# A change to a kernel

A Trainium2 kernel in Tile for eight cores. Each change is traced through the code before it is run; then its result is given, and at the end why.

## The inputs

From the reference program:

~~~python
kernel_name = 'mk_adj_preln_d1_adj_r2_e1ec0a'
_drawn_inputs = setup_float32
def setup_float32(seed: int=0):
    np.random.seed(seed)
    _w = jnp.asarray
    def _rec_inputs():
        import jax
        import jax.numpy as jnp
        _gk = jax.random.key(0)
        x = -0.0002928 + 1 * jax.random.normal(jax.random.fold_in(_gk, 1), (2048, 256), jnp.float32)
        _a = jax.random.bernoulli(jax.random.fold_in(_gk, 2), 0.00390625, (2048, 2048))
        _a = jnp.logical_or(_a, jnp.swapaxes(_a, -1, -2))
        _a = jnp.logical_or(_a, jnp.eye(2048, dtype=bool))
        _af = _a.astype(jnp.float32)
        adj = _af
        return (x, adj)
    x, adj = _rec_inputs()
    def _L0_gnn_setup():
        import jax, jax.numpy as jnp
        import numpy as np
        N = 4096
        D = 256
        L = 2
        NEG_SLOPE = 0.01
        def _gat_layer(x, W, adj):
            proj = x @ W
            Wh, Ws = jnp.split(proj, 2, axis=-1)
            scores = Wh @ Ws.T
            a = jax.nn.softmax(scores, axis=-1) * adj
            out = a @ Wh
            out = out + x
            return jax.nn.leaky_relu(out, NEG_SLOPE)
        key = jax.random.key(0)
        k1, k2, k3 = jax.random.split(key, 3)
        inputs = jax.random.normal(k1, (N, D), dtype=jnp.float32)
        adj = jax.random.randint(k2, (N, N), 0, 2).astype(jnp.float32)
        W_stack = jax.random.normal(k3, (L, D, 2 * D), dtype=jnp.float32) * (1.0 / np.sqrt(D))
        return {'inputs': inputs, 'adj': adj, 'W_stack': W_stack}
    _L0_gnn_all = _L0_gnn_setup()
    _L0_gnn_in = {k: v for k, v in _L0_gnn_all.items() if k in ('W_stack',)}
    del _L0_gnn_all
    return {'x': x, 'adj': adj, 'L0_gnn_W_stack': _L0_gnn_in['W_stack']}
def setup_float32(seed=0):
    import zlib
    import numpy as np
    out = dict(_drawn_inputs(seed))
    spreads = {}
    factors = {}
    for name, (base, spread) in spreads.items():
        noise = np.random.default_rng([zlib.crc32(name.encode()), seed]).standard_normal(out[name].shape)
        drawn = base * np.exp(spread * noise) if base else spread * noise
        out[name] = jnp.asarray(drawn.astype(out[name].dtype))
    for name, factor in factors.items():
        out[name] = (out[name] * factor).astype(out[name].dtype)
    return out
def setup_inputs():
    return {k: jnp.asarray(v).astype(jnp.bfloat16) for k, v in setup_float32(0).items()}
~~~

## The kernel

This version passes the check below.

~~~python
import concourse.bass as bass
from concourse import mybir
from concourse.masks import make_identity
ALU = mybir.AluOpType
ACTF = mybir.ActivationFunctionType
AX = mybir.AxisListType.X
BF = mybir.dt.bfloat16
F32 = mybir.dt.float32
NC = 8
D = 256
N = 2048
EPS = 1e-5
def input_shard_spec():
    rows = (("core_a", "core_b", "hbm"), None)
    return {"x": rows, "adj": rows}
def kernel(tc, ins, outs):
    nc = tc.nc
    x, adj, w = ins["x"], ins["adj"], ins["L0_gnn_W_stack"]
    out = outs[0]
    v, act, pe, gp = nc.vector, nc.scalar, nc.tensor, nc.gpsimd
    with (
        tc.sbuf_pool(name="const", bufs=1) as cp,
        tc.sbuf_pool(name="work", bufs=3) as wp,
        tc.sbuf_pool(name="small", bufs=4) as sp,
        tc.psum_pool(name="ps", bufs=2) as pp,
    ):
        ident = cp.tile([128, 128], BF, name="ident")
        warm = cp.tile([128, 512], BF, name="warm")
        epsb = cp.tile([128, 1], F32, name="epsb")
        x_sb = cp.tile([128, 2, D], BF, name="x_sb")
        w_sb = cp.tile([128, 2, 2, 512], BF, name="w_sb")
        adj_sb = cp.tile([128, 2, N], BF, name="adj_sb")
        adjT = [[cp.tile([128, 8, 128], BF, name=f"adjT{i}{p}") for p in range(2)] for i in range(2)]
        hT_send = [[cp.tile([128, 2 * 128], BF, name=f"hTs{l}{t}") for t in range(2)] for l in range(2)]
        hT_all = [[cp.tile([128, 8, 2 * 128], BF, name=f"hTa{l}{t}") for t in range(2)] for l in range(2)]
        v_send = [[cp.tile([128, D], BF, name=f"vs{l}{t}") for t in range(2)] for l in range(2)]
        v_all = [[cp.tile([128, 8, D], BF, name=f"va{l}{t}") for t in range(2)] for l in range(2)]
        gT = [[cp.tile([128, 2, 128], BF, name=f"gT{l}{t}") for t in range(2)] for l in range(2)]
        h_nat = [[cp.tile([128, D], BF, name=f"h{l}{t}") for t in range(2)] for l in range(2)]
        y_send = [cp.tile([128, D], BF, name=f"ys{t}") for t in range(2)]
        y_all = [cp.tile([128, 8, D], BF, name=f"ya{t}") for t in range(2)]
        a_sb = [cp.tile([128, 2, D], BF, name=f"a{l}") for l in range(2)]
        shared = [t[:] for l in range(2) for t in hT_all[l] + v_all[l]] + [t[:] for t in y_all]
        xv = x.rearrange("(t p) d -> p t d", p=128)
        nc.sync.dma_start(out=x_sb[:, 0, :], in_=xv[:, 0, :])
        act.dma_start(out=x_sb[:, 1, :], in_=xv[:, 1, :])
        wv = w.rearrange("l (k p) e -> p l k e", p=128)
        nc.sync.dma_start(out=w_sb[:, 0], in_=wv[:, 0])
        act.dma_start(out=adj_sb[:, 0, :], in_=adj[0:128, :])
        nc.sync.dma_start(out=w_sb[:, 1], in_=wv[:, 1])
        nc.sync.dma_start(out=adj_sb[:, 1, :], in_=adj[128:256, :])
        v.memset(warm[:], 0.0)
        v.memset(epsb[:], EPS)
        make_identity(nc, ident[:])
        act.preload_act_table_set("natural_log_exp_and_others")
        def pt(shape, dt, tag, name):
            return pp.tile(shape, dt, tag=tag, name=name)
        with tc.collective(replica_groups=[list(range(NC))], shared_outs=shared, sems=10) as cc:
            sems = list(cc.sems)
            def bcast(dst, src):
                s = sems.pop(0)
                inc = cc.remote_dma_broadcast_einops(
                    dst[:], src[:], remote_sem=s, repeat="R p f -> S p R f")
                cc.wait_inc(s, inc, acquire=[dst[:]])
            wps = pt([128, 512], F32, "t", "wps")
            for _ in range(8):
                pe.matmul(wps[:], warm[:, 0:128], warm[:], start=True, stop=True)
            for t in range(2):
                st = sp.tile([128, 6], F32, name="st")
                mv = sp.tile([128, 2], F32, name="mv")
                rs = sp.tile([128, 1], F32, name="rs")
                hp = wp.tile([128, D], BF, name="hp")
                v.bn_stats(st[:], x_sb[:, t, :])
                v.bn_aggr(mv[:], st[:])
                act.activation(rs[:], mv[:, 1:2], ACTF.Ln, bias=epsb[:])
                act.activation(rs[:], rs[:], ACTF.Exp, scale=-0.5)
                v.tensor_scalar(hp[:], x_sb[:, t, :], mv[:, 0:1], rs[:], ALU.subtract, ALU.mult)
                tp = pt([128, 2, 128], BF, "t", "tp")
                for k in range(2):
                    pe.transpose(tp[:, k, :], hp[:, k * 128:(k + 1) * 128], ident[:])
                v.tensor_scalar(hT_send[0][t][:], tp[:].rearrange("p a b -> p (a b)"), 0.0, None, ALU.max)
                bcast(hT_all[0][t], hT_send[0][t])
                gp.tensor_scalar(h_nat[0][t][:], hp[:], 0.0, None, ALU.max)
            def score_weights(l):
                wt = pt([128, 4, D], BF, "t", "wt")
                wT = wp.tile([128, 4, D], BF, name="wT")
                for half in range(2):
                    for ec in range(2):
                        for dc in range(2):
                            pe.transpose(
                                wt[:, half * 2 + ec, dc * 128:(dc + 1) * 128],
                                w_sb[:, l, dc, half * 256 + ec * 128: half * 256 + ec * 128 + 128], ident[:])
                act.copy(wT[:], wt[:])
                ap_ = pt([128, 2, D], F32, "z", "ap_")
                for dc in range(2):
                    for ec in range(2):
                        pe.matmul(ap_[:, dc, :], wT[:, ec, dc * 128:(dc + 1) * 128], wT[:, 2 + ec, :],
                                  start=(ec == 0), stop=(ec == 1))
                act.copy(a_sb[l][:], ap_[:])
            def project(l, t):
                hT = hT_send[l][t]
                g = pt([128, 2, 128], F32, "z", "g")
                for dc in range(2):
                    for k in range(2):
                        pe.matmul(g[:, dc, :], a_sb[l][:, k, dc * 128:(dc + 1) * 128],
                                  hT[:, k * 128:(k + 1) * 128], start=(k == 0), stop=(k == 1))
                act.copy(gT[l][t][:], g[:])
                vp = pt([128, D], F32, "z", "vp")
                for k in range(2):
                    pe.matmul(vp[:], hT[:, k * 128:(k + 1) * 128], w_sb[:, l, k, 0:256],
                              start=(k == 0), stop=(k == 1))
                act.copy(v_send[l][t][:], vp[:])
                bcast(v_all[l][t], v_send[l][t])
            score_weights(0)
            for t in range(2):
                project(0, t)
            adj_v = adj_sb[:].rearrange("p i (r q j) -> p i q r j", r=8, q=2)
            for i in range(2):
                for p in range(2):
                    at = pt([128, 8, 128], BF, "t", "at")
                    for r in range(8):
                        pe.transpose(at[:, r, :], adj_v[:, i, p, r, :], ident[:])
                    act.copy(adjT[i][p][:], at[:])
            score_weights(1)
            def make_state(i):
                return dict(
                    nm=sp.tile([128, 2], F32, name="nm"),
                    rr=sp.tile([128, 2], F32, name="rr"),
                    z=[None, None], i=i)
            def block(l, st, p):
                i = st["i"]
                s_ps = pt([128, 8, 128], F32, "s", "s_ps")
                for half in range(2):
                    for k in range(2):
                        pe.matmul(
                            s_ps[:, half * 4:half * 4 + 4, :],
                            gT[l][i][:, k, :],
                            hT_all[l][p][:, half * 4:half * 4 + 4, k * 128:(k + 1) * 128],
                            start=(k == 0), stop=(k == 1))
                v.tensor_reduce(st["nm"][:, p:p + 1], s_ps[:].rearrange("p a b -> p (a b)"), AX, ALU.max, negate=True)
                e = wp.tile([128, 8, 128], BF, name="e")
                act.activation(e[:], s_ps[:], ACTF.Exp, bias=st["nm"][:, p:p + 1],
                               accum_out=st["rr"][:, p:p + 1])
                et = pt([128, 8, 128], BF, "t", "et")
                for r in range(8):
                    pe.transpose(et[:, r, :], e[:, r, :], ident[:])
                ptm = wp.tile([128, 8, 128], BF, name="ptm")
                v.tensor_tensor(ptm[:], et[:], adjT[i][p][:], ALU.mult)
                z = pt([128, D], F32, "z", "z")
                for r in range(8):
                    pe.matmul(z[:], ptm[:, r, :], v_all[l][p][:, r, :], start=(r == 0), stop=(r == 7))
                st["z"][p] = z
                if p == 0:
                    za = wp.tile([128, D], F32, name="za")
                    act.copy(za[:], z[:])
                    st["z"][0] = za
            def finish(l, st):
                i = st["i"]
                nm, rr = st["nm"], st["rr"]
                m = sp.tile([128, 1], F32, name="m")
                f = sp.tile([128, 2], F32, name="f")
                fr = sp.tile([128, 2], F32, name="fr")
                r = sp.tile([128, 1], F32, name="r")
                c = sp.tile([128, 2], F32, name="c")
                v.tensor_tensor(m[:], nm[:, 0:1], nm[:, 1:2], ALU.min)
                act.activation(f[:], nm[:], ACTF.Exp, bias=m[:], scale=-1.0)
                v.tensor_tensor_reduce(fr[:], f[:], rr[:], 1.0, 0.0, ALU.mult, ALU.add, r[:])
                v.reciprocal(r[:], r[:])
                v.tensor_scalar(c[:], f[:], r[:], None, ALU.mult)
                t1 = wp.tile([128, D], F32, name="t1")
                t2 = wp.tile([128, D], F32, name="t2")
                v.scalar_tensor_tensor(t1[:], st["z"][0][:], c[:, 0:1], h_nat[l][i][:], ALU.mult, ALU.add)
                v.scalar_tensor_tensor(t2[:], st["z"][1][:], c[:, 1:2], t1[:], ALU.mult, ALU.add)
                if l == 0:
                    v.scalar_tensor_tensor(h_nat[1][i][:], t2[:], 0.01, t2[:], ALU.mult, ALU.max)
                    tp = pt([128, 2, 128], BF, "t", "tp")
                    for k in range(2):
                        pe.transpose(tp[:, k, :], h_nat[1][i][:, k * 128:(k + 1) * 128], ident[:])
                    v.tensor_copy(hT_send[1][i][:], tp[:].rearrange("p a b -> p (a b)"))
                    bcast(hT_all[1][i], hT_send[1][i])
                    project(1, i)
                else:
                    lk = wp.tile([128, D], F32, name="lk")
                    v.scalar_tensor_tensor(lk[:], t2[:], 0.01, t2[:], ALU.mult, ALU.max)
                    v.tensor_tensor(y_send[i][:], lk[:], x_sb[:, i, :], ALU.add)
                    bcast(y_all[i], y_send[i])
                    ov = out.rearrange("(r t p) d -> p t r d", r=8, t=2)
                    nc.sync.dma_start(out=ov[:, i], in_=y_all[i][:])
            s0, s1 = make_state(0), make_state(1)
            block(0, s0, 0)
            block(0, s0, 1)
            block(0, s1, 0)
            finish(0, s0)
            block(0, s1, 1)
            finish(0, s1)
            s0, s1 = make_state(0), make_state(1)
            block(1, s0, 0)
            block(1, s1, 0)
            block(1, s0, 1)
            block(1, s1, 1)
            finish(1, s0)
            finish(1, s1)
~~~

## The check

Each version is built for the chip and then run in the instruction-level simulator with its race detector on. The run must end, and the outputs must be finite and agree with the reference within bounds. A version can fail by a data race, a semaphore race, a deadlock, NaN or inf, wrong values, a read of memory that it has not written, or a refusal by the build. The simulator fills memory that was never written with NaN and refuses most reads of bytes that still belong to an earlier tile. Tile gives a tile its slot at its first write; tiles of one tag take their slots in the order in which the code first writes them, while other ready work may be reordered; a deadlock over slots is found when the kernel is built.

## Change 1, to the kernel above

~~~diff
--- before.py
+++ after.py
@@ -6,10 +6,20 @@
 AX = mybir.AxisListType.X
 BF = mybir.dt.bfloat16
 F32 = mybir.dt.float32
+ET = mybir.EngineType
 NC = 8
 D = 256
 N = 2048
 EPS = 1e-5
+ORDER_0 = """
+S a  MX a  EX a  S b  MX b  EX b
+AT 00  AT 01  SW 1
+T a  MK a  S c  T b  MK b  FA a  PV a  T1 a  MX c  EX c  PV b  T2 a  AT 10
+S d  HT a  T c  G a  MX d  EX d  MK c  AT 11  PV c  FA c  T1 c
+T d  MK d  S e  PV d  MX e  T2 c  EX e  HT c  G c  S f  MX f  EX f
+T e  MK e  PV e  ZA e  S g  T f  MK f  PV f  ZA f  MX g  EX g  S h  MX h  EX h
+T g  MK g  FA e  T1 e  PV g  T h  MK h  T2 e  FA f  T1 f  PV h  T2 f
+"""
 def input_shard_spec():
     rows = (("core_a", "core_b", "hbm"), None)
     return {"x": rows, "adj": rows}
@@ -18,18 +28,22 @@
     x, adj, w = ins["x"], ins["adj"], ins["L0_gnn_W_stack"]
     out = outs[0]
     v, act, pe, gp = nc.vector, nc.scalar, nc.tensor, nc.gpsimd
+    def after(inst, earlier):
+        tc.add_manual_dep(inst.ins, earlier.ins.name,
+                          mybir.DependencyInfo(mybir.DependencyClass.Sync, mybir.DependencyReason.DATA),
+                          reason="exchange first")
     with (
         tc.sbuf_pool(name="const", bufs=1) as cp,
-        tc.sbuf_pool(name="work", bufs=3) as wp,
-        tc.sbuf_pool(name="small", bufs=4) as sp,
+        tc.sbuf_pool(name="work", bufs=4) as wp,
+        tc.sbuf_pool(name="small", bufs=8) as sp,
         tc.psum_pool(name="ps", bufs=2) as pp,
     ):
         ident = cp.tile([128, 128], BF, name="ident")
         warm = cp.tile([128, 512], BF, name="warm")
         epsb = cp.tile([128, 1], F32, name="epsb")
         x_sb = cp.tile([128, 2, D], BF, name="x_sb")
-        w_sb = cp.tile([128, 2, 2, 512], BF, name="w_sb")
-        adj_sb = cp.tile([128, 2, N], BF, name="adj_sb")
+        w_sb = [cp.tile([128, 2, 512], BF, name=f"w_sb{l}") for l in range(2)]
+        adj_sb = [cp.tile([128, N], BF, name=f"adj_sb{i}") for i in range(2)]
         adjT = [[cp.tile([128, 8, 128], BF, name=f"adjT{i}{p}") for p in range(2)] for i in range(2)]
         hT_send = [[cp.tile([128, 2 * 128], BF, name=f"hTs{l}{t}") for t in range(2)] for l in range(2)]
         hT_all = [[cp.tile([128, 8, 2 * 128], BF, name=f"hTa{l}{t}") for t in range(2)] for l in range(2)]
@@ -39,164 +53,211 @@
         h_nat = [[cp.tile([128, D], BF, name=f"h{l}{t}") for t in range(2)] for l in range(2)]
         y_send = [cp.tile([128, D], BF, name=f"ys{t}") for t in range(2)]
         y_all = [cp.tile([128, 8, D], BF, name=f"ya{t}") for t in range(2)]
-        a_sb = [cp.tile([128, 2, D], BF, name=f"a{l}") for l in range(2)]
+        w2T = cp.tile([128, 2, D], BF, name="w2T")
+        wT = cp.tile([128, 4, D], BF, name="wT")
+        a_sb = cp.tile([128, 2, D], BF, name="a_sb")
         shared = [t[:] for l in range(2) for t in hT_all[l] + v_all[l]] + [t[:] for t in y_all]
         xv = x.rearrange("(t p) d -> p t d", p=128)
-        nc.sync.dma_start(out=x_sb[:, 0, :], in_=xv[:, 0, :])
-        act.dma_start(out=x_sb[:, 1, :], in_=xv[:, 1, :])
         wv = w.rearrange("l (k p) e -> p l k e", p=128)
-        nc.sync.dma_start(out=w_sb[:, 0], in_=wv[:, 0])
-        act.dma_start(out=adj_sb[:, 0, :], in_=adj[0:128, :])
-        nc.sync.dma_start(out=w_sb[:, 1], in_=wv[:, 1])
-        nc.sync.dma_start(out=adj_sb[:, 1, :], in_=adj[128:256, :])
+        nc.sync.dma_start(out=x_sb[:], in_=xv)
+        act.dma_start(out=w_sb[0][:], in_=wv[:, 0])
+        nc.sync.dma_start(out=adj_sb[0][:], in_=adj[0:128, :])
+        nc.sync.dma_start(out=w_sb[1][:], in_=wv[:, 1])
+        adj1_load = nc.sync.dma_start(out=adj_sb[1][:], in_=adj[128:256, :])
         v.memset(warm[:], 0.0)
         v.memset(epsb[:], EPS)
         make_identity(nc, ident[:])
         act.preload_act_table_set("natural_log_exp_and_others")
         def pt(shape, dt, tag, name):
             return pp.tile(shape, dt, tag=tag, name=name)
-        with tc.collective(replica_groups=[list(range(NC))], shared_outs=shared, sems=10) as cc:
+        with (
+            tc.collective(replica_groups=[list(range(NC))], shared_outs=shared, sems=10) as cc,
+            tc.manual_schedule(engines={ET.PE, ET.Activation, ET.DVE}),
+        ):
             sems = list(cc.sems)
             def bcast(dst, src):
                 s = sems.pop(0)
                 inc = cc.remote_dma_broadcast_einops(
                     dst[:], src[:], remote_sem=s, repeat="R p f -> S p R f")
                 cc.wait_inc(s, inc, acquire=[dst[:]])
-            wps = pt([128, 512], F32, "t", "wps")
-            for _ in range(8):
-                pe.matmul(wps[:], warm[:, 0:128], warm[:], start=True, stop=True)
-            for t in range(2):
-                st = sp.tile([128, 6], F32, name="st")
-                mv = sp.tile([128, 2], F32, name="mv")
-                rs = sp.tile([128, 1], F32, name="rs")
-                hp = wp.tile([128, D], BF, name="hp")
-                v.bn_stats(st[:], x_sb[:, t, :])
-                v.bn_aggr(mv[:], st[:])
-                act.activation(rs[:], mv[:, 1:2], ACTF.Ln, bias=epsb[:])
-                act.activation(rs[:], rs[:], ACTF.Exp, scale=-0.5)
-                v.tensor_scalar(hp[:], x_sb[:, t, :], mv[:, 0:1], rs[:], ALU.subtract, ALU.mult)
+            wps = pt([128, 512], F32, "z", "wps")
+            def fill(n):
+                for _ in range(n):
+                    pe.matmul(wps[:], warm[:, 0:128], warm[:], start=True, stop=True)
+            fill(6)
+            st = sp.tile([128, 2, 6], F32, name="st")
+            mv = sp.tile([128, 2, 2], F32, name="mv")
+            rs = sp.tile([128, 2], F32, name="rs")
+            hp = [wp.tile([128, D], BF, name="hp") for _ in range(2)]
+            for t in range(2):
+                v.bn_stats(st[:, t, :], x_sb[:, t, :])
+            for t in range(2):
+                v.bn_aggr(mv[:, t, :], st[:, t, :])
+            act.activation(rs[:], mv[:, :, 1], ACTF.Ln, bias=epsb[:])
+            act.activation(rs[:], rs[:], ACTF.Exp, scale=-0.5)
+            wt = pt([128, 2, D], BF, "t", "wt")
+            for ec in range(2):
+                for dc in range(2):
+                    pe.transpose(wt[:, ec, dc * 128:(dc + 1) * 128],
+                                 w_sb[0][:, dc, 256 + ec * 128: 384 + ec * 128], ident[:])
+            act.copy(w2T[:], wt[:])
+            for t in range(2):
+                v.tensor_scalar(hp[t][:], x_sb[:, t, :], mv[:, t, 0:1], rs[:, t:t + 1], ALU.subtract, ALU.mult)
+            whT = [wp.tile([128, 2, 128], BF, name="whT") for _ in range(2)]
+            tps = []
+            for t in range(2):
                 tp = pt([128, 2, 128], BF, "t", "tp")
                 for k in range(2):
-                    pe.transpose(tp[:, k, :], hp[:, k * 128:(k + 1) * 128], ident[:])
+                    pe.transpose(tp[:, k, :], hp[t][:, k * 128:(k + 1) * 128], ident[:])
                 v.tensor_scalar(hT_send[0][t][:], tp[:].rearrange("p a b -> p (a b)"), 0.0, None, ALU.max)
                 bcast(hT_all[0][t], hT_send[0][t])
-                gp.tensor_scalar(h_nat[0][t][:], hp[:], 0.0, None, ALU.max)
-            def score_weights(l):
+            for t in range(2):
+                hT = hT_send[0][t]
+                wh = pt([128, 2, 128], F32, "s", "wh")
+                for ec in range(2):
+                    for k in range(2):
+                        pe.matmul(wh[:, ec, :], w_sb[0][:, k, ec * 128:(ec + 1) * 128],
+                                  hT[:, k * 128:(k + 1) * 128], start=(k == 0), stop=(k == 1))
+                act.copy(whT[t][:], wh[:])
+            for t in range(2):
+                hT = hT_send[0][t]
+                vp = pt([128, D], F32, "t", "vp")
+                for k in range(2):
+                    pe.matmul(vp[:], hT[:, k * 128:(k + 1) * 128], w_sb[0][:, k, 0:256],
+                              start=(k == 0), stop=(k == 1))
+                g = pt([128, 2, 128], F32, "s", "g")
+                for dc in range(2):
+                    for k in range(2):
+                        pe.matmul(g[:, dc, :], w2T[:, k, dc * 128:(dc + 1) * 128],
+                                  whT[t][:, k, :], start=(k == 0), stop=(k == 1))
+                act.copy(gT[0][t][:], g[:])
+                last = v.tensor_copy(v_send[0][t][:], vp[:])
+                bcast(v_all[0][t], v_send[0][t])
+            after(adj1_load, last)
+            for t in range(2):
+                v.tensor_scalar(h_nat[0][t][:], hp[t][:], 0.0, None, ALU.max)
+            blocks = {}
+            rows = {}
+            for n, (l, i, p) in dict(
+                a=(0, 0, 0), b=(0, 0, 1), c=(0, 1, 0), d=(0, 1, 1),
+                e=(1, 0, 0), f=(1, 1, 0), g=(1, 0, 1), h=(1, 1, 1),
+            ).items():
+                if (l, i) not in rows:
+                    rows[l, i] = dict(
+                        nm=sp.tile([128, 2], F32, name="nm"), rr=sp.tile([128, 2], F32, name="rr"), z=[None, None])
+                blocks[n] = (l, i, p, rows[l, i], {})
+            def S(n):
+                l, i, p, row, b = blocks[n]
+                b["s"] = pt([128, 8, 128], F32, "s", "s_ps")
+                for half in range(2):
+                    for k in range(2):
+                        pe.matmul(b["s"][:, half * 4:half * 4 + 4, :], gT[l][i][:, k, :],
+                                  hT_all[l][p][:, half * 4:half * 4 + 4, k * 128:(k + 1) * 128],
+                                  start=(k == 0), stop=(k == 1))
+            def MX(n):
+                l, i, p, row, b = blocks[n]
+                v.tensor_reduce(row["nm"][:, p:p + 1], b["s"][:].rearrange("p a b -> p (a b)"),
+                                AX, ALU.max, negate=True)
+            def EX(n):
+                l, i, p, row, b = blocks[n]
+                b["e"] = wp.tile([128, 8, 128], BF, name="e")
+                act.activation(b["e"][:], b["s"][:], ACTF.Exp, bias=row["nm"][:, p:p + 1],
+                               accum_out=row["rr"][:, p:p + 1])
+            def T(n):
+                l, i, p, row, b = blocks[n]
+                b["et"] = pt([128, 8, 128], BF, "t", "et")
+                for r in range(8):
+                    pe.transpose(b["et"][:, r, :], b["e"][:, r, :], ident[:])
+            def MK(n):
+                l, i, p, row, b = blocks[n]
+                b["pt"] = wp.tile([128, 8, 128], BF, name="ptm")
+                v.tensor_tensor(b["pt"][:], b["et"][:], adjT[i][p][:], ALU.mult)
+            def PV(n):
+                l, i, p, row, b = blocks[n]
+                z = pt([128, D], F32, "z", "z")
+                for r in range(8):
+                    pe.matmul(z[:], b["pt"][:, r, :], v_all[l][p][:, r, :], start=(r == 0), stop=(r == 7))
+                row["z"][p] = z
+            def ZA(n):
+                l, i, p, row, b = blocks[n]
+                za = wp.tile([128, D], F32, name="za")
+                act.copy(za[:], row["z"][p][:])
+                row["z"][p] = za
+            def FA(n):
+                l, i, p, row, b = blocks[n]
+                nm, rr = row["nm"], row["rr"]
+                m = sp.tile([128, 1], F32, name="m")
+                f = sp.tile([128, 2], F32, name="f")
+                fr = sp.tile([128, 2], F32, name="fr")
+                r = sp.tile([128, 1], F32, name="r")
+                c = row["c"] = sp.tile([128, 2], F32, name="c")
+                v.tensor_tensor(m[:], nm[:, 0:1], nm[:, 1:2], ALU.min)
+                act.activation(f[:], nm[:], ACTF.Exp, bias=m[:], scale=-1.0)
+                v.tensor_tensor_reduce(fr[:], f[:], rr[:], 1.0, 0.0, ALU.mult, ALU.add, r[:])
+                v.reciprocal(r[:], r[:])
+                v.tensor_scalar(c[:], f[:], r[:], None, ALU.mult)
+            def T1(n):
+                l, i, p, row, b = blocks[n]
+                t1 = row["t1"] = wp.tile([128, D], F32, name="t1")
+                v.scalar_tensor_tensor(t1[:], row["z"][0][:], row["c"][:, 0:1], h_nat[l][i][:], ALU.mult, ALU.add)
+            def T2(n):
+                l, i, p, row, b = blocks[n]
+                t2 = wp.tile([128, D], F32, name="t2")
+                v.scalar_tensor_tensor(t2[:], row["z"][1][:], row["c"][:, 1:2], row["t1"][:], ALU.mult, ALU.add)
+                if l == 0:
+                    v.scalar_tensor_tensor(h_nat[1][i][:], t2[:], 0.01, t2[:], ALU.mult, ALU.max)
+                    return
+                lk = wp.tile([128, D], F32, name="lk")
+                v.scalar_tensor_tensor(lk[:], t2[:], 0.01, t2[:], ALU.mult, ALU.max)
+                v.tensor_tensor(y_send[i][:], lk[:], x_sb[:, i, :], ALU.add)
+                bcast(y_all[i], y_send[i])
+                ov = out.rearrange("(r t p) d -> p t r d", r=8, t=2)
+                nc.sync.dma_start(out=ov[:, i], in_=y_all[i][:])
+            def HT(n):
+                l, i, p, row, b = blocks[n]
+                tp = pt([128, 2, 128], BF, "t", "tp")
+                for k in range(2):
+                    pe.transpose(tp[:, k, :], h_nat[1][i][:, k * 128:(k + 1) * 128], ident[:])
+                act.copy(hT_send[1][i][:], tp[:].rearrange("p a b -> p (a b)"))
+                bcast(hT_all[1][i], hT_send[1][i])
+            def G(n):
+                l, i, p, row, b = blocks[n]
+                hT = hT_send[1][i]
+                g = pt([128, 2, 128], F32, "z", "g")
+                for dc in range(2):
+                    for k in range(2):
+                        pe.matmul(g[:, dc, :], a_sb[:, k, dc * 128:(dc + 1) * 128],
+                                  hT[:, k * 128:(k + 1) * 128], start=(k == 0), stop=(k == 1))
+                act.copy(gT[1][i][:], g[:])
+                vp = pt([128, D], F32, "z", "vp")
+                for k in range(2):
+                    pe.matmul(vp[:], hT[:, k * 128:(k + 1) * 128], w_sb[1][:, k, 0:256],
+                              start=(k == 0), stop=(k == 1))
+                act.copy(v_send[1][i][:], vp[:])
+                bcast(v_all[1][i], v_send[1][i])
+            def AT(n):
+                i, p = int(n[0]), int(n[1])
+                adj_v = adj_sb[i][:].rearrange("p (r q j) -> p q r j", r=8, q=2)
+                at = pt([128, 8, 128], BF, "t", "at")
+                for r in range(8):
+                    pe.transpose(at[:, r, :], adj_v[:, p, r, :], ident[:])
+                act.copy(adjT[i][p][:], at[:])
+            def SW(n):
                 wt = pt([128, 4, D], BF, "t", "wt")
-                wT = wp.tile([128, 4, D], BF, name="wT")
                 for half in range(2):
                     for ec in range(2):
                         for dc in range(2):
                             pe.transpose(
                                 wt[:, half * 2 + ec, dc * 128:(dc + 1) * 128],
-                                w_sb[:, l, dc, half * 256 + ec * 128: half * 256 + ec * 128 + 128], ident[:])
+                                w_sb[1][:, dc, half * 256 + ec * 128: half * 256 + ec * 128 + 128], ident[:])
                 act.copy(wT[:], wt[:])
                 ap_ = pt([128, 2, D], F32, "z", "ap_")
                 for dc in range(2):
                     for ec in range(2):
                         pe.matmul(ap_[:, dc, :], wT[:, ec, dc * 128:(dc + 1) * 128], wT[:, 2 + ec, :],
                                   start=(ec == 0), stop=(ec == 1))
-                act.copy(a_sb[l][:], ap_[:])
-            def project(l, t):
-                hT = hT_send[l][t]
-                g = pt([128, 2, 128], F32, "z", "g")
-                for dc in range(2):
-                    for k in range(2):
-                        pe.matmul(g[:, dc, :], a_sb[l][:, k, dc * 128:(dc + 1) * 128],
-                                  hT[:, k * 128:(k + 1) * 128], start=(k == 0), stop=(k == 1))
-                act.copy(gT[l][t][:], g[:])
-                vp = pt([128, D], F32, "z", "vp")
-                for k in range(2):
-                    pe.matmul(vp[:], hT[:, k * 128:(k + 1) * 128], w_sb[:, l, k, 0:256],
-                              start=(k == 0), stop=(k == 1))
-                act.copy(v_send[l][t][:], vp[:])
-                bcast(v_all[l][t], v_send[l][t])
-            score_weights(0)
-            for t in range(2):
-                project(0, t)
-            adj_v = adj_sb[:].rearrange("p i (r q j) -> p i q r j", r=8, q=2)
-            for i in range(2):
-                for p in range(2):
-                    at = pt([128, 8, 128], BF, "t", "at")
-                    for r in range(8):
-                        pe.transpose(at[:, r, :], adj_v[:, i, p, r, :], ident[:])
-                    act.copy(adjT[i][p][:], at[:])
-            score_weights(1)
-            def make_state(i):
-                return dict(
-                    nm=sp.tile([128, 2], F32, name="nm"),
-                    rr=sp.tile([128, 2], F32, name="rr"),
-                    z=[None, None], i=i)
-            def block(l, st, p):
-                i = st["i"]
-                s_ps = pt([128, 8, 128], F32, "s", "s_ps")
-                for half in range(2):
-                    for k in range(2):
-                        pe.matmul(
-                            s_ps[:, half * 4:half * 4 + 4, :],
-                            gT[l][i][:, k, :],
-                            hT_all[l][p][:, half * 4:half * 4 + 4, k * 128:(k + 1) * 128],
-                            start=(k == 0), stop=(k == 1))
-                v.tensor_reduce(st["nm"][:, p:p + 1], s_ps[:].rearrange("p a b -> p (a b)"), AX, ALU.max, negate=True)
-                e = wp.tile([128, 8, 128], BF, name="e")
-                act.activation(e[:], s_ps[:], ACTF.Exp, bias=st["nm"][:, p:p + 1],
-                               accum_out=st["rr"][:, p:p + 1])
-                et = pt([128, 8, 128], BF, "t", "et")
-                for r in range(8):
-                    pe.transpose(et[:, r, :], e[:, r, :], ident[:])
-                ptm = wp.tile([128, 8, 128], BF, name="ptm")
-                v.tensor_tensor(ptm[:], et[:], adjT[i][p][:], ALU.mult)
-                z = pt([128, D], F32, "z", "z")
-                for r in range(8):
-                    pe.matmul(z[:], ptm[:, r, :], v_all[l][p][:, r, :], start=(r == 0), stop=(r == 7))
-                st["z"][p] = z
-                if p == 0:
-                    za = wp.tile([128, D], F32, name="za")
-                    act.copy(za[:], z[:])
-                    st["z"][0] = za
-            def finish(l, st):
-                i = st["i"]
-                nm, rr = st["nm"], st["rr"]
-                m = sp.tile([128, 1], F32, name="m")
-                f = sp.tile([128, 2], F32, name="f")
-                fr = sp.tile([128, 2], F32, name="fr")
-                r = sp.tile([128, 1], F32, name="r")
-                c = sp.tile([128, 2], F32, name="c")
-                v.tensor_tensor(m[:], nm[:, 0:1], nm[:, 1:2], ALU.min)
-                act.activation(f[:], nm[:], ACTF.Exp, bias=m[:], scale=-1.0)
-                v.tensor_tensor_reduce(fr[:], f[:], rr[:], 1.0, 0.0, ALU.mult, ALU.add, r[:])
-                v.reciprocal(r[:], r[:])
-                v.tensor_scalar(c[:], f[:], r[:], None, ALU.mult)
-                t1 = wp.tile([128, D], F32, name="t1")
-                t2 = wp.tile([128, D], F32, name="t2")
-                v.scalar_tensor_tensor(t1[:], st["z"][0][:], c[:, 0:1], h_nat[l][i][:], ALU.mult, ALU.add)
-                v.scalar_tensor_tensor(t2[:], st["z"][1][:], c[:, 1:2], t1[:], ALU.mult, ALU.add)
-                if l == 0:
-                    v.scalar_tensor_tensor(h_nat[1][i][:], t2[:], 0.01, t2[:], ALU.mult, ALU.max)
-                    tp = pt([128, 2, 128], BF, "t", "tp")
-                    for k in range(2):
-                        pe.transpose(tp[:, k, :], h_nat[1][i][:, k * 128:(k + 1) * 128], ident[:])
-                    v.tensor_copy(hT_send[1][i][:], tp[:].rearrange("p a b -> p (a b)"))
-                    bcast(hT_all[1][i], hT_send[1][i])
-                    project(1, i)
-                else:
-                    lk = wp.tile([128, D], F32, name="lk")
-                    v.scalar_tensor_tensor(lk[:], t2[:], 0.01, t2[:], ALU.mult, ALU.max)
-                    v.tensor_tensor(y_send[i][:], lk[:], x_sb[:, i, :], ALU.add)
-                    bcast(y_all[i], y_send[i])
-                    ov = out.rearrange("(r t p) d -> p t r d", r=8, t=2)
-                    nc.sync.dma_start(out=ov[:, i], in_=y_all[i][:])
-            s0, s1 = make_state(0), make_state(1)
-            block(0, s0, 0)
-            block(0, s0, 1)
-            block(0, s1, 0)
-            finish(0, s0)
-            block(0, s1, 1)
-            finish(0, s1)
-            s0, s1 = make_state(0), make_state(1)
-            block(1, s0, 0)
-            block(1, s1, 0)
-            block(1, s0, 1)
-            block(1, s1, 1)
-            finish(1, s0)
-            finish(1, s1)
+                act.copy(a_sb[:], ap_[:])
+            steps = dict(S=S, MX=MX, EX=EX, T=T, MK=MK, PV=PV, ZA=ZA, FA=FA, T1=T1, T2=T2, HT=HT, G=G, AT=AT, SW=SW)
+            words = ORDER_0.split()
+            for step, n in zip(words[0::2], words[1::2]):
+                steps[step](n)
~~~

### Trace

1. The diff in order.
- `ET` and `ORDER_0` are added.
- `after` adds a manual dependency.
- `work` goes to 4 buffers and `small` to 8.
- `w_sb` and `adj_sb` split into two tiles each. `w2T` and one `wT` become constants, and one `a_sb` takes the place of two.
- The x load becomes one DMA and `w_sb[0]` moves to the scalar queue. `adj1_load` is kept for `after`.
- `tc.manual_schedule` is opened over PE, Activation and DVE.
- `wps` moves to tag `z`.
- The prologue batches the norm for both row tiles. It builds layer 0's `gT` through `whT` and `w2T`, and `vp` uses tag `t`.
- `h_nat[0]` moves from GpSimd to DVE.
- `block` and `finish` become steps issued in the order of `ORDER_0`.

2. PSUM space. Tag `s` is largest at `[128, 8, 128]` F32 = 4096 bytes, two banks, so two slots take 4 banks. Tag `t` is largest at 2048 bytes (`et`, `at`, and SW's `wt` with 4·256·2), so two slots take 2 banks. Tag `z` is largest at `wps` and `ap_`, 2048 bytes, so two slots take 2 banks. The total is 8 banks of 8. Each S matmul writes 4·128 = 512 fp32 columns, one bank, which is the limit the Trainium skill gives.

3. With three engines held to written order, does any slot wait on a reader written later? Tag `t`: wt, tp0, tp1, vp0, vp1, at00, at01, SW's wt, et a, et b, at10, tp(a), et c, at11, et d, tp(c), et e, f, g, h. It is enough if the reader of the tile two earlier is written before each tile.
- For tp1 that is `act.copy(w2T[:], wt[:])`, written before it.
- vp0 needs tp0's `v.tensor_scalar(hT_send...)`, and vp1 needs tp1's; both are earlier.
- at00 needs the `v_send` copy of vp0, earlier.
- et b needs SW's `act.copy(wT[:], wt[:])`, earlier.
- at10 needs MK a, tp(a) needs MK b, and et c needs at10's copy. The order has `MK b ... AT 10`, then `HT a  T c`.
- at11 needs `HT a`'s copy; et d needs `MK c`; tp(c) needs at11's copy; et e needs `MK d`.
- et f needs HT c's copy, et g needs `MK e`, and et h needs `MK f`. All stand earlier.

4. Tag `s`: wh0, wh1, g0, g1, S a to S h. g0 needs the copy of wh0, and S a needs the copy of g0. S c needs `EX a`, S d `EX b`, S e `EX c` (line 3), S f `EX d` (line 4), S g `EX e`, and S h `EX f`, which stands in line 5 before `T e`. No later reader is needed.

5. Tag `z`: wps, ap_, z a, z b, g(a), vp(a), z c, z d, g(c), vp(c), z e, z f, z g, z h. `fill(6)` is the only user of wps, so its slot is free for z a. z b needs ap_'s copy. g(a) needs `T1 a`, and vp(a) needs `T2 a`; both end line 3. z c needs g(a)'s copy, and z d needs vp(a)'s. g(c) needs `T1 c` (end of line 4), and vp(c) needs `T2 c`, which precedes `G c`. z g needs `ZA e` and z h needs `ZA f`; both are in line 6. The written order is therefore one order that satisfies every slot and data edge.

6. Does each step find its data written before it?
- `FA a` reads both columns of `nm` and `rr`; `MX b  EX b` are in line 1. `FA c` follows `EX d`, `FA e` follows `EX g`, and `FA f` follows `EX h`.
- Rows: e and g share `rows[1,0]` with p = 0 and 1; f and h share `rows[1,1]`. So `T1 e` reads the `za` of e and `T2 e` reads z g.
- `MK c` needs `adjT[1][0]` from `AT 10`, earlier; `MK d` needs `AT 11`, earlier. Layer 1 reuses these tiles.
- `S e` needs `gT[1][0]` from `G a` and `hT_all[1][0]` from `HT a`. `S f` follows `G c`. `S g` needs `hT_all[1][1]` from `HT c`.
- `a_sb` comes from `SW 1` before `G a`.

7. Exchange between cores. `bcast` is called 2 + 2 + 2 + 2 + 2 = 10 times against `sems=10`, each popping its own semaphore. Every destination in `shared` receives one broadcast and every send tile is written once, so no count is shared. Each wait on a layer tile is preceded on every core by that core's own send, so a strict PE order closes no cycle between cores.

8. Does `after(adj1_load, last)` make a cycle? The load was traced first and is tied to a later copy. `last` copies vp of t = 1, which rests on `hT_send[0][1]`, `w_sb[0]` and slots, and never on `adj_sb[1]`. The first reader of that tile is `AT 10`, long after `last` on PE. If the edge is taken in the other sense, `last` waits for a load that needs nothing, which is also acyclic. The queue used by the broadcasts is not visible, but `last` depends on no broadcast, so a blocked load ahead of one would still be released.

9. Arithmetic of the new layer-0 path. `w2T[:, ec, :]` holds columns 256 onward transposed, that is Ws transposed. `wh` is Wh transposed by e-chunk. `g[:, dc, :]` sums `w2T[:, k, dc]` transposed times `whT[:, k, :]`, giving Ws·Wh_i over d. S contracts d with `hT_all`, giving Wh_i·Ws_j as the reference does. Each accumulation pair ends before the next `start` in the same bank, so cleared written-bits harm no open group.

10. Norm batching. `mv[:, :, 1]` is `[128, 2]` with step 2, written by both `bn_aggr`; `rs` is `[128, 2]`, and `rs[:, t:t + 1]` is a `[P, 1]` scalar. The two `hp` tiles fit in four slots and `h_nat[0]` reads them before any reuse.

11. Operand legality. `T1 a` now reads z straight from PSUM, with `h_nat` and `c` in SBUF: one PSUM tensor input, as the Trainium skill's PSUM page permits for VectorE. MK reads et from PSUM and adjT from SBUF. Removing the GpSimd `h_nat` leaves no reader without a writer, since the DVE loop writes both tiles before `T1 a`.

12. SBUF growth is a few tens of KiB at most: e and ptm at 4·2 KiB each, F32 temporaries at 4 KiB per tag. This is far under 208 KiB.

13. Weighing. No fault was followed to a failure. The riskiest new access is PSUM slot reuse under a fixed engine order, above all vp of `G a` and `G c` on tag `z`; `T2 a` and `T2 c`, placed before those steps, close it. What remains open is the builder's treatment of the forward manual edge and of the manual schedule, whose lines are not printed. The forecast is a pass.

Verdict before the run: it passes the check (chance of passing: 82 in 100).

### Result

The version passed the check.

## Why change 1 passed

A near version read memory that it had not written, or went out of bounds:

~~~text
concourse.bass_interp.WorkerFailure: Worker process crashed during simulation: 1 (exit code 1), 2 (exit code 1), 3 (exit code 1), 4 (exit code 1), 6 (exit code 1), 7 (exit code 1), 8 (exit code 1)
Worker 1 raised RuntimeError: Attempt to read data for sbuf tensor gT11_137 (id: 37) accessed memory that's uninitialized
(The other workers' errors are in this exception's `raised`, and on stderr.)
~~~

From that version to this one:

~~~diff
--- before.py
+++ after.py
@@ -17,5 +17,5 @@
 T a  MK a  S c  T b  MK b  FA a  PV a  T1 a  MX c  EX c  PV b  T2 a  AT 10
 S d  HT a  T c  G a  MX d  EX d  MK c  AT 11  PV c  FA c  T1 c
-T d  MK d  S e  PV d  MX e  T2 c  EX e  HT c  S f  G c  MX f  EX f
+T d  MK d  S e  PV d  MX e  T2 c  EX e  HT c  G c  S f  MX f  EX f
 T e  MK e  PV e  ZA e  S g  T f  MK f  PV f  ZA f  MX g  EX g  S h  MX h  EX h
 T g  MK g  FA e  T1 e  PV g  T h  MK h  T2 e  FA f  T1 f  PV h  T2 f
~~~

The program order in `ORDER_0` decides whether each layer-1 tile has a writer before its reader. `words` is walked pair by pair, and `steps[step](n)` emits instructions in exactly that order. Step `S` for `f=(1, 1, 0)` reads `gT[1][1]`, and its only writer is `act.copy(gT[1][i][:], g[:])` in `G c`, since `c=(0, 1, 0)` gives `i` = 1. The passing line has `HT c  G c  S f`, so the copy is emitted before the matmuls that read it.

The near version had `HT c  S f  G c`. Its message names `gT11_137`, and `name=f"gT{l}{t}"` makes that `gT[1][1]`. The two lines that differ swap only these two steps, so the message fits this read. `S h` also reads that tile but stood after `G c` in both versions.

The rule rests on the code and the message: a read traced before the tile's only write has no earlier writer to wait for, and the simulator refused this read of never-written bytes.

In the kernel before the change, `finish(0, s1)` ran `project(1, i)`, which wrote the tile before `block(1, s1, 0)`. Functions called in a written sequence gave that order; now the string alone gives it. The near version on a chip: not run.

The trace in hindsight. The forecast was right. Step 6 decided it: "`S f` follows `G c`" is the very edge the near version broke, though step 13 ranked the PSUM slot of `vp` above it. One detail is false: step 5 says of `T1 a` and `T2 a` "both end line 3"; that line ends with `AT 10`, and `T1 a` is its eighth step of thirteen. Both still precede `G a`, so the conclusion stands. The remaining counts recompute: 4 + 2 + 2 = 8 PSUM banks, and ten broadcasts for `sems=10`. Step 8 guessed at the sense of the manual edge and left the broadcast queue open. The pass settles that the edge and the manual schedule build and end in the simulator.

To carry over. When a kernel's steps are moved into a hand-written order string, check for each step that every tile it reads, here `gT[1][1]` for `S f`, is written earlier, by a step standing earlier in the string or by code before it.
